# A change to a kernel

A Trainium2 kernel in raw Bass. Each change is traced through the code before it is run; then its result is given, and at the end why.

## The inputs

From the reference program:

~~~python
kernel_name = 'mk_perceiver_d2_seqx_r4_be23e5'
~~~

The reference program's inputs, by name, type and shape:

~~~text
x: float32 [32, 32, 256]
ctx_1024: float32 [32, 257, 256]
L0_xattn_w_q: float32 [256, 256]
L0_xattn_w_k: float32 [256, 256]
L0_xattn_w_v: float32 [256, 256]
L0_xattn_w_o: float32 [256, 256]
L0_xattn_b_o: float32 [256]
L0_attn_norm_w: float32 [256]
L0_attn_W_in: float32 [1024, 256]
L0_attn_conv_w: float32 [512, 1, 4]
L0_attn_conv_b: float32 [512]
L0_attn_W_x: float32 [192, 512]
L0_attn_W_dt: float32 [512, 64]
L0_attn_b_dt: float32 [512]
L0_attn_A_log: float32 [512, 64]
L0_attn_Dp: float32 [512]
L0_attn_W_out: float32 [256, 512]
L0_ffn_g1: float32 [256]
L0_ffn_g2: float32 [256]
L0_ffn_Wq: float32 [256, 256]
L0_ffn_Wkc: float32 [64, 256]
L0_ffn_Wvc: float32 [64, 256]
L0_ffn_Wo: float32 [256, 256]
L0_ffn_Wr: float32 [8, 256]
L0_ffn_expert_bias: float32 [8]
L0_ffn_sW1: float32 [256, 256]
L0_ffn_sW2: float32 [256, 256]
L0_ffn_sW3: float32 [256, 256]
L0_ffn_eW1: float32 [8, 256, 256]
L0_ffn_eW2: float32 [8, 256, 256]
L0_ffn_eW3: float32 [8, 256, 256]
L1_attn_Wq: float32 [256, 256]
L1_attn_Wk: float32 [256, 256]
L1_attn_Wv: float32 [256, 256]
L1_attn_conv_q: float32 [256, 4]
L1_attn_conv_k: float32 [256, 4]
L1_attn_conv_v: float32 [256, 4]
L1_attn_W_init: float32 [1, 16, 16, 16]
L1_attn_ln_gamma: float32 [16]
L1_attn_ln_beta: float32 [16]
L1_attn_Wg: float32 [256, 256]
L1_attn_Wo: float32 [256, 256]
L1_ffn_gate_w: float32 [256, 8]
L1_ffn_gate_b: float32 [8]
L1_ffn_w1: float32 [8, 256, 512]
L1_ffn_b1: float32 [8, 512]
L1_ffn_w2: float32 [8, 512, 256]
L1_ffn_b2: float32 [8, 256]
~~~

## The kernel

This version passes the check below. Parts that the changes do not touch are left out, as marked.

~~~python
from contextlib import ExitStack
import concourse.bass as bass
import numpy as np
from concourse import mybir
ALU = mybir.AluOpType
ACT = mybir.ActivationFunctionType
AX = mybir.AxisListType
F32 = mybir.dt.float32
BF16 = mybir.dt.bfloat16
U32 = mybir.dt.uint32
P = 128
B = 32
L = 32
T = B * L
D = 256
DC = D // P
HALF = 512
NH = T // HALF
TT = T // P
SK = 257
XH = 16
DK = D // XH
HPC = P // DK
DI = 512
IC = DI // P
NS = 64
KW = 4
E = 8
FH = 512
BIG = 1e30
NORMS = [(0, "xn", 2), (1, "mn", 2), (1, "mr", 0), (2, "fn", 2), (2, "fr", 0), (2, "f2", 0), (3, "dn", 2),
         (4, "tn", 2), (5, "gn", 2)]
# ... lines 33 to 43 stand in the diff
        self.nc, self.ctx, self.made, self.base = nc, ctx, {}, {}
        self.count = {}
        for stage, n, means in NORMS:
            if stage >= first:
                for kind, events in (("in", 1), ("mean", means), ("xc", means), ("sq", NH), ("var", NH), ("sd", NH), ("rec", NH), ("bc", NH),
                                     ("out", NH if means else NH * DC)):
                    self.add(f"{n}_{kind}", f"norm_{kind}", events)
        for stage, n, groups, a, d in DENSE:
# ... lines 52 to 58 stand in the diff
        total = self.count.get(shared, 0)
        self.base[name] = (shared, total)
        self.count[shared] = total + events
    def __getitem__(self, name):
        name = self.base.get(name, (name, 0))[0]
        if name not in self.made:
            self.made[name] = self.ctx.enter_context(self.nc.semaphore(name))
        return self.made[name]
    def at(self, name, n):
        return self[name], self.base.get(name, (name, 0))[1] + n
class Chain:
    def __init__(self, eng, sem):
        self.eng, self.sem, self.n = eng, sem, 0
    def link(self, ins):
        self.n += 1
        ins.then_inc(self.sem, 1)
        self.eng.wait_ge(self.sem, self.n)
# ... lines 76 to 80 left out
def build(nc, A, out, first=0, last=5):
    ctx = ExitStack()
    with ctx:
        S = Sems(nc, ctx, first)
        ar = ctx.enter_context(nc.sbuf_tensor("arena", [P, 51 * 1024], F32))
        ps = ctx.enter_context(nc.psum_tensor("ps", [P, 8, HALF], F32))
        vlast = nc.dram_tensor("vlast", (B, D), F32, kind="Internal").ap()
        dist = nc.dram_tensor("dist", (TT, P, SK), F32, kind="Internal").ap()
        def view(off, *shape):
            n = int(np.prod(shape))
            v = ar[:, off:off + n]
            if len(shape) == 1:
                return v
            names = "abcd"[:len(shape)]
            return v.rearrange(f"p ({' '.join(names)}) -> p {' '.join(names)}", **dict(zip(names, shape)))
        def bview(off, *shape):
            n = int(np.prod(shape))
            v = ar[:, off:off + (n + 1) // 2].bitcast(BF16)
            if len(shape) == 1:
                return v
            names = "abcd"[:len(shape)]
            return v.rearrange(f"p ({' '.join(names)}) -> p {' '.join(names)}", **dict(zip(names, shape)))
        K = 1024
        xT = view(0, DC, T)
        CONST = 44 * K
        EXTRA = 46 * K + 64
        ident = view(CONST, P)
        mean_w = view(CONST + 128, P)
        hmask = view(CONST + 256, HPC)
        ones = view(CONST + 264, 32)
        eps = view(CONST + 424, 4)
        identb = bview(CONST + 428, P)
# ... lines 113 to 117 left out
        def load(sp, name, *pairs, shared=None):
            if shared:
                S.add(name, shared, 16 * len(pairs))
            for dst, src in pairs:
                sp.dma_start(dst, src).then_inc(S[name], 16)
# ... lines 123 to 125 left out
        def dense_pe(pe, name, groups, owners, banks):
            nb = len(banks)
            for g, (rows, pairs) in enumerate(groups):
# ... lines 129 to 131 left out
                for k, (lhsT, rhs) in enumerate(pairs):
                    dst = ps[0:rows, banks[g % nb], 0:rhs.shape[-1]]
                    last_mm = nc.tensor.matmul(dst, lhsT, rhs, start=(k == 0), stop=(k == len(pairs) - 1))
# ... lines 135 to 137 left out
        def norm_pe(pe, name, src, sq, rms=False):
            if not rms:
                pe.wait_ge(*S.at(f"{name}_in", 1))
                for h in range(NH):
                    for c in range(DC):
                        mm = nc.tensor.matmul(ps[:, h, :], mean_w, half(src, c, h), start=(c == 0), stop=(c == 1))
# ... lines 144 to 152 left out
            for h in range(NH):
                pe.wait_ge(*S.at(f"{name}_rec", h + 1))
                for t in range(4 * h, 4 * h + 4):
                    mm = nc.tensor.transpose(ps[:, 2 + h, (t % 4) * P:(t % 4 + 1) * P],
                                             n_r[:, t:t + 1].broadcast_to([P, P]), ident)
                mm.then_inc(S[f"{name}_bc"], 1)
        def norm_act(act, name, src, sq, eps_n, rms=False):
            for h in range(NH):
# ... lines 161 to 164 left out
                nc.scalar.activation(sq[:, :, h * HALF:(h + 1) * HALF], src[:, :, h * HALF:(h + 1) * HALF],
# ... lines 166 to 170 left out
        def norm_dve(ch, name, src, xc, dst, rms=False, gain=None):
            dve = ch.eng
            if not rms:
                for h in range(NH):
                    dve.wait_ge(*S.at(f"{name}_mean", h + 1))
                    sl = slice(h * HALF, (h + 1) * HALF)
                    nc.vector.tensor_tensor(xc[:, :, sl], src[:, :, sl],
# ... lines 178 to 183 left out
            for h in range(NH):
                dve.wait_ge(*S.at(f"{name}_bc", h + 1))
                sl = slice(h * HALF, (h + 1) * HALF)
                if gain is None:
                    nc.vector.tensor_tensor(dst[:, :, sl], xc[:, :, sl],
                                            ps[:, 2 + h:3 + h, :].broadcast_to([P, DC, HALF]),
                                            ALU.mult).then_inc(S[f"{name}_out"], 1)
                else:
                    for c in range(DC):
                        nc.vector.scalar_tensor_tensor(out=dst[:, c, sl], in0=xc[:, c, sl],
                                                       scalar=gain[:, c:c + 1], in1=ps[:, 2 + h, :],
                                                       op0=ALU.mult, op1=ALU.mult).then_inc(S[f"{name}_out"], 1)
            dve.wait_ge(*S.at(f"{name}_out", NH if gain is None else NH * DC))
        x0 = dict(
            wq=view(20 * K, DC, D), wk=view(20 * K + 512, DC, D), wv=view(21 * K, DC, D), wo=view(21 * K + 512, DC, D),
            bo=view(22 * K, DC),
            slope=bview(22 * K + 16, 4, P), pos=bview(22 * K + 16 + 256, SK + 1),
            cl=view(37 * K, DC, B), vl=view(37 * K + 64, D),
            slope32=view(36 * K, 4, P), pos32=view(36 * K + 512, SK),
            dmask=view(22 * K + 512, HALF),
            ctx=[view(23 * K + 520 * j, DC, SK) for j in range(2)],
            kT=[view(25 * K + 520 * j, DC, SK) for j in range(2)],
            v=[view(27 * K + 512 * j, 2, D) for j in range(2)],
            v2=[view(28 * K + 256 * j, D) for j in range(2)],
            qb=[view(28 * K + 512 + 512 * j, HALF) for j in range(2)],
            p=[view(30 * K + 1040 * j, 4, SK) for j in range(2)],
# ... lines 210 to 214 left out
        def x_load(sp):
            load(sp, "ld_const", (ident, A["c_ident"]), (mean_w, A["c_mean"]), (hmask, A["c_hmask"]),
                 (ones, A["c_ones"]), (eps, A["c_eps"]),
                 (iota8, A["c_iota8"]), (xT, A["x"]))
        def x_loads(sp):
            load(sp, "ld_x", (x0["wq"], A["L0_xattn_w_q"]), (x0["wk"], A["L0_xattn_w_k"]),
                 (x0["wv"], A["L0_xattn_w_v"]), (x0["wo"], A["L0_xattn_w_o"]), (x0["bo"], A["L0_xattn_b_o"]), (x0["cl"], A["ctx_lastT"]),
                 (x0["slope32"][0:6], A["c_slope"]), (x0["pos32"][0:6], A["c_pos"]), (x0["dmask"], A["c_dmask"]), shared="loads")
            def ctx_load(b, j):
                sp.dma_start(x0["ctx"][j], A["ctxT"][:, :, bass.ds(b * SK, SK)]).then_inc(S[f"x_ctx{j}"], 16)
            def v2_load(b, j):
                sp.dma_start(x0["v2"][j][0:1], vlast[bass.ds(b, 1), :]).then_inc(S[f"x_v2{j}"], 16)
# ... lines 227 to 239 left out
        def x_pe(pe):
# ... lines 241 to 248 left out
                mm = nc.tensor.matmul(ps[0:B, 0, 0:D], x0["cl"][:, k, :], x0["wv"][:, k, :], start=(k == 0), stop=(k == 1))
            mm.then_inc(S["x_vl"], 1)
            def proj(b, j, i):
# ... lines 252 to 255 left out
                pe.wait_ge(*S.at(f"x_ctx{j}", 16 * (i + 1)))
# ... lines 257 to 266 left out
            def scores(b, j):
                pe.wait_ge(S["x_kev"], b + 1)
                pe.wait_ge(S["x_qblk"], 2 * b + 2)
# ... lines 270 to 277 left out
            def tail(b, j, i, vev):
                pe.wait_ge(S["x_norm"], b + 1)
                pe.wait_ge(S["x_vev"], vev)
                for t in range(3):
                    rows = min(P, SK - t * P)
# ... lines 283 to 317 left out
        def x_act(act):
            act.wait_ge(S["ld_const"], dma_n["ld_const"])
            norm_act(act, "xn", Xn, Xo, 0)
            def keys(b, j):
                act.wait_ge(S["x_k"], b + 1)
                nc.scalar.copy(x0["kT"][j], ps[:, 4:6, 0:SK]).then_inc(S["x_kev"], 1)
# ... lines 324 to 329 left out
            def turned(b):
                act.wait_ge(S["x_pt"], 3 * b + 1)
                act.wait_ge(S["x_or"], b + 1)
                nc.scalar.copy(x0["pT"][:, 0, :], ps[:, 4, :]).then_inc(S["x_pt0ev"], 1)
                act.wait_ge(S["x_pt"], 3 * b + 3)
                nc.scalar.copy(x0["pT2"][0:1, :], ps[0:1, 6, :]).then_inc(S["x_pt2ev"], 1)
# ... lines 336 to 349 left out
        def x_dve(ch):
# ... lines 351 to 360 left out
            nc.vector.tensor_copy(x0["vl"][0:B], ps[0:B, 0, 0:D]).then_inc(S["x_vlast"], 1)
            nc.vector.tensor_copy(x0["slope"][0:6], x0["slope32"][0:6]).then_inc(S["x_alibi"], 1)
            nc.vector.tensor_copy(x0["pos"][0:6, 0:SK], x0["pos32"][0:6]).then_inc(S["x_alibi"], 1)
# ... lines 364 to 366 left out
            def maxima(b, j):
                dve.wait_ge(S["x_s"], b + 1)
                nc.vector.tensor_reduce(x0["st"][j][:, 2, :], ps[:, 0:4, 0:SK], AX.X, ALU.max).then_inc(S["x_mx0"], 1)
# ... lines 370 to 372 left out
            def sums(b, j):
                dve.wait_ge(S["x_exp"], 4 * b + 4)
                nc.vector.reciprocal(x0["st"][j][:, 2, :], x0["st"][j][:, 1, :]).then_inc(S["x_rec"], 1)
            def outs(b):
# ... lines 377 to 381 left out
                nc.vector.tensor_reduce(Xo[:, :, bass.ds(b * L, L)],
                                        x0["om"].rearrange("p (c h q) -> p c q h", c=DC, h=HPC),
                                        AX.X, ALU.add).then_inc(S["x_or"], 1)
# ... lines 385 to 408 left out
        def x_pool(pool):
            pool.wait_ge(S["ld_const"], dma_n["ld_const"])
            pool.wait_ge(*S.at("xq_ev_d", 4))
            def qblk(b, j):
                if not isinstance(b, int) or b >= 2:
                    pool.wait_ge(S["x_s"], b - 1)
                for c in range(DC):
                    nc.gpsimd.tensor_tensor(
                        x0["qb"][j][:, c * 256:(c + 1) * 256].rearrange("p (h q) -> p h q", h=HPC),
                        Xq[:, c, bass.ds(b * L, L)].unsqueeze(1).broadcast_to([P, HPC, L]),
                        hmask.unsqueeze(2).broadcast_to([P, HPC, L]), ALU.mult).then_inc(S["x_qblk"], 1)
            def normed(b, j):
                pool.wait_ge(S["x_rec"], b + 1)
                nc.gpsimd.tensor_tensor(x0["p"][j], x0["p"][j],
                                        x0["st"][j][:, 2, :].unsqueeze(2).broadcast_to([P, 4, SK]),
                                        ALU.mult).then_inc(S["x_norm"], 1)
# ... lines 425 to 538 left out
        def m_act(act):
# ... lines 540 to 577 left out
            def c_copy(nn, par):
# ... lines 579 to 581 left out
                nc.scalar.copy(m_cb[:, par, :], ps[:, 6 + par, :]).then_inc(S["m_cc"], 1)
            def decay(w, slot, cp, n, h):
                if not isinstance(w, int) or w >= 4:
                    act.wait_ge(S["m_hs"], w - 3)
                for cc in range(2):
                    c = 2 * cp + cc
                    nc.scalar.activation(
                        m_da[:, slot, cc * HALF:(cc + 1) * HALF].rearrange("p (b t) -> p b t", t=L)[:, :, 1:L],
                        half(m_delta, c, h).rearrange("p (b t) -> p b t", t=L)[:, :, 1:L], ACT.Exp,
                        scale=m_a[:, c, bass.ds(n, 1)]).then_inc(S["m_dec"], 1)
# ... lines 592 to 607 left out
        def m_dve(ch):
# ... lines 609 to 626 left out
            for h in range(NH):
# ... lines 628 to 633 left out
                nc.vector.scalar_tensor_tensor(out=p, in0=p, scalar=LOG1P[0], in1=e,
                                               op0=ALU.add, op1=ALU.mult).then_inc(S["m_log"], 1)
# ... lines 636 to 645 left out
            def scans(w, n0):
                for cp in range(2):
# ... lines 648 to 650 left out
                    nc.vector.tensor_tensor_scan(m_h[:, sl, :], m_da[:, sl, :], m_h[:, sl, :], 0.0,
                                                 ALU.mult, ALU.add).then_inc(S["m_hs"], 1)
            for h in range(NH):
# ... lines 654 to 663 left out
                for c in range(IC):
                    nc.vector.scalar_tensor_tensor(out=half(m_xm, c, h), in0=half(m_u, c, h),
                                                   scalar=m_dp[:, c:c + 1], in1=ps[:, c, :],
                                                   op0=ALU.mult, op1=ALU.add).then_inc(S["my_ev"], 1)
# ... lines 668 to 672 left out
        def m_pool(pool):
            pool.wait_ge(*S.at("mn_out", 2))
            nc.gpsimd.tensor_tensor(xT, xT, U[1], ALU.add).then_inc(S["m_res"], 1)
            nc.gpsimd.memset(m_da.rearrange("p a t -> p (a t)"), 0.0).then_inc(S["m_ready"], 1)
            for h in range(NH):
# ... lines 678 to 681 left out
                nc.gpsimd.tensor_tensor(m_delta[:, :, sl], m_delta[:, :, sl], m_p[:, :, sl],
                                        ALU.add).then_inc(S["m_delta"], 1)
# ... lines 684 to 727 left out
        def route_dve(ch, n, R, renorm):
# ... lines 729 to 760 left out
            v.tensor_tensor(R["e1"], R["e1"], R["e2"], ALU.add).then_inc(S[n + "_cm"], 1)
            dve.wait_ge(S[n + "_cT"], 1)
            ln(v.tensor_copy(R["cT"][0:E, :], ps[0:E, 5:7, :].rearrange("p a b -> p (a b)")))
        def route_parts(ch, n, R):
            rest, part = R["cT"], R["part"]
# ... lines 766 to 774 left out
        def route_pool(pool, n, R, stage_in):
            pool.wait_ge(*S.at(stage_in, 1))
            nc.gpsimd.memset(R["part"].rearrange("p k t -> p (k t)"), 0.0).then_inc(S[n + "_zero"], 1)
# ... lines 778 to 798 left out
        def f_load(sp):
# ... lines 800 to 803 left out
            sp.dma_start(f_w13[1], A["L0_ffn_sW13"]).then_inc(S["fe_wt1"], 16)
            sp.dma_start(f_w2[1], A["L0_ffn_sW2"]).then_inc(S["fe_wt1"], 16)
# ... lines 806 to 817 left out
        def f_pe(pe):
# ... lines 819 to 844 left out
            def turn(t):
                pe.wait_ge(S["f_norm"], t + 1)
                for hd in range(4):
                    mm = nc.tensor.transpose(ps[:, 4 + t % 2, hd * P:(hd + 1) * P], f_S[t % 2][:, hd, :], ident)
                mm.then_inc(S["f_pt"], 1)
                pe.wait_ge(S["f_ptev"], t + 1)
                if t >= 2:
                    pe.wait_ge(S["f_oev"], 2 * t - 2)
                nc.tensor.matmul(ps[:, 6 + t % 2, :], f_v[:, t, :], f_pT[t % 2], start=True,
                                 stop=True).then_inc(S["f_pv"], 1)
            pe.wait_ge(S["f_vev"], 2)
            sc(0)
            for t in range(TT):
                if t + 1 < TT:
                    sc(t + 1)
                turn(t)
# ... lines 861 to 866 left out
            def up(v, h, j, e):
                for f in range(2):
                    for part in range(2):
                        if not isinstance(v, int) or v or f:
                            pe.wait_ge(S[("fe_sa", "fe_sb")[part]], 2 * v + f)
                        for k in range(DC):
                            mm = nc.tensor.matmul(ps[:, 4 + part, :],
                                                  f_w13[j][:, k, part * D + f * P:part * D + (f + 1) * P],
                                                  half(U[2], k, h), start=(k == 0), stop=(k == 1))
                        mm.then_inc(S["fe_ab"], 1)
                    if f == 0 and e is not None:
                        if not isinstance(v, int) or v >= 2:
# ... lines 879 to 889 left out
            up(0, 0, 1, None)
            up(1, 1, 1, None)
            down(0, 0, 1, True, False)
            def expert_pair(i, first_pair):
                for j in range(2):
                    v = 4 * i + 2 + 2 * j
                    pe.wait_ge(*S.at(f"fe_wt{j}", 32 * i + 32 + 32 * j))
                    up(v, 0, j, 2 * i + j)
                    down(v - 1, 1, 1 - j, first_pair and j == 0, False)
                    up(v + 1, 1, j, 2 * i + j)
                    down(v, 0, j, False, False)
            expert_pair(0, True)
            with pe.Fori(1, E // 2) as i:
                expert_pair(i, False)
            down(2 * E + 1, 1, 1, False, True)
        def f_act(act):
# ... lines 906 to 908 left out
            for n in range(2):
                act.wait_ge(S["f_v"], n + 1)
                nc.scalar.copy(f_v[:, 4 * n:4 * n + 4, :].rearrange("p a b -> p (a b)"), ps[:, 6 + n, :])\
                    .then_inc(S["f_vev"], 1)
            for t in range(TT + 1):
# ... lines 914 to 919 left out
                if t >= 1:
# ... lines 921 to 923 left out
                    nc.scalar.copy(f_pT[(t - 1) % 2], ps[:, 4 + (t - 1) % 2, :]).then_inc(S["f_ptev"], 1)
# ... lines 925 to 927 left out
            def gate(r, f):
                act.wait_ge(S["fe_ab"], 2 * r + 1)
                if not isinstance(r, int) or r >= 2:
# ... lines 931 to 934 left out
            with act.Fori(1, E + 1) as i:
                for r in range(4):
                    gate(4 * i + r, r % 2)
        def f_dve(ch):
            dve = ch.eng
            norm_dve(ch, "fn", xT, U[1], U[1])
# ... lines 941 to 943 left out
            for g in range(6):
                dve.wait_ge(*S.at("fq_mm", g + 1))
                dst = half(f_q, g // 2, g % 2) if g < 4 else f_k[:, (g - 4) * HALF:(g - 3) * HALF]
                nc.vector.tensor_scalar(dst, ps[:, g, :], 0.125 if g < 4 else 1.0, None,
                                        ALU.mult).then_inc(S["fq_ev_d"], 1)
            def soft(t):
# ... lines 950 to 953 left out
                nc.vector.tensor_tensor(f_S[t % 2].rearrange("p (o c) k -> p o c k", o=2),
                                        ps[:, 2 * (t % 2):2 * (t % 2) + 2, 0:2 * P].rearrange("p o (c k) -> p o c k", c=2),
                                        f_neg.unsqueeze(1).unsqueeze(1).broadcast_to([P, 2, 2, P]), ALU.add).then_inc(S["f_sm"], 1)
                dve.wait_ge(S["f_sm"], t + 1)
                ch.link(nc.vector.tensor_reduce(st[:, 2, :], f_S[t % 2], AX.X, ALU.max))
# ... lines 959 to 968 left out
            for g in range(4):
                m, h = g // 2, g % 2
                dve.wait_ge(*S.at("fw_mm", g + 1))
                ch.link(nc.vector.tensor_tensor(half(U[1], m, h), half(U[1], m, h),
                                                ps[:, (0, 1, 6, 7)[g], :], ALU.add))
# ... lines 974 to 977 left out
            def product(v, r, h, f, e):
# ... lines 979 to 982 left out
                if not isinstance(v, int) or v >= 2:
                    dve.wait_ge(S["fe_w2"], v - 1)
                if e:
                    dve.wait_ge(S["fe_c"], v - 1)
                    ins = nc.vector.tensor_tensor(f_h[h][:, f, :], f_sb, ps[:, 6 + h, :], ALU.mult)
# ... lines 988 to 994 left out
            with dve.Fori(1, E + 1) as i:
# ... lines 996 to 1000 left out
            for g in range(4):
                ch.link(nc.vector.tensor_tensor(half(xT, g // 2, g % 2), half(xT, g // 2, g % 2),
                                                ps[:, g, :], ALU.add))
        def heads_out(dve, t):
            dve.wait_ge(S["f_pv"], t + 1)
            for o in range(2):
                r = slice(64 * o, 64 * o + 64)
                nc.vector.tensor_copy(f_o[r, :, t * P:(t + 1) * P],
                                      ps[r, 6 + t % 2, :].rearrange("p (o c q) -> p o c q", c=2, o=2)[:, o, :, :])\
                    .then_inc(S["f_oev"], 1)
        def f_pool(pool):
            route_pool(pool, "fr", f_R, "fn_in")
            for t in range(TT):
                pool.wait_ge(S["f_rec"], t + 1)
                nc.gpsimd.tensor_tensor(f_S[t % 2], f_S[t % 2],
                                        f_st[t % 2][:, 2, :].unsqueeze(2).broadcast_to([P, 4, P]),
                                        ALU.mult).then_inc(S["f_norm"], 1)
            pool.wait_ge(*S.at("f2_in", 1))
            nc.gpsimd.tensor_tensor(xT, xT, U[1], ALU.add).then_inc(S["f_res"], 1)
        IP = SK + 1
# ... lines 1021 to 1028 stand in the diff
        d_D = view(17 * K, L, SK)
        d_t = view(25 * K + 256, L, SK)
        d_from = bview(34 * K, L, 2, IP)
        d_up = bview(17 * K, L, IP)
        d_V = bview(21 * K + 256, L, IP)
# ... lines 1034 to 1080 stand in the diff
            for g in range(TT):
                for k in range(DC):
                    mm = nc.tensor.matmul(ps[:, 4, g:g + 1], U[2][:, k, g * P:(g + 1) * P], ones[:, 0:1],
                                          start=(k == 0), stop=(k == 1))
# ... lines 1085 to 1102 stand in the diff
                for j in range(2):
                    tile(2 * i + j, j, i)
            for n in range(L):
                pe.wait_ge(S["d_v"], n + 1)
                j = L - 1 - n
                for t, rows in enumerate(ROWS):
                    mm = nc.tensor.transpose(
                        ps[0:rows, t, :].bitcast(BF16)[:, j * B:(j + 1) * B],
# ... lines 1111 to 1160 stand in the diff
            nc.vector.tensor_scalar(d_m2, U[1], -2.0, None, ALU.mult).then_inc(S["d_m2"], 1)
# ... lines 1162 to 1168 stand in the diff
                                        ALU.max).then_inc(S["d_clip"], 1)
            clip(0, 0)
            clip(1, 1)
            with dve.Fori(1, TT // 2) as i:
                for j in range(2):
                    clip(2 * i + j, j)
            R = d_R[0:B]
            ch.link(nc.vector.memset(R[:, 0, :], BIG))
            ch.link(nc.vector.memset(R[:, 0, 0:1], 0.0))
            ch.link(nc.vector.memset(R[:, 1:L + 1, 0:1], BIG))
            dve.wait_ge(S["d_back"], 16)
            with dve.Fori(0, L) as j:
                prev = R[:, bass.ds(j, 1), :].rearrange("p a i -> p (a i)")
                cur = R[:, bass.ds(j + 1, 1), :].rearrange("p a i -> p (a i)")
                nc.vector.tensor_tensor(d_min[0:B], prev[:, 1:IP], prev[:, 0:SK], ALU.min).then_inc(S["d_fwd"], 1)
                dve.wait_ge(S["d_fwd"], 2 * j + 1)
                nc.vector.tensor_tensor_scan(cur[:, 1:IP], d_min[0:B],
                                             d_D[0:B, bass.ds(j, 1), :].rearrange("p a i -> p (a i)"), BIG,
                                             ALU.min, ALU.add).then_inc(S["d_fwd"], 1)
                dve.wait_ge(S["d_fwd"], 2 * j + 2)
            cd, cu, cl = R[:, 0:L, 0:SK], R[:, 1:L + 1, 0:SK], R[:, 0:L, 1:IP]
            t = d_t[0:B]
            lf, dg, up = d_from[0:B, :, 0], d_from[0:B, :, 1], d_up[0:B]
            ch.link(nc.vector.tensor_tensor(t, cd, cu, ALU.min))
            nc.vector.tensor_tensor(lf[:, :, IP - 1:0:-1], cl, t, ALU.is_lt).then_inc(S["d_choice"], 1)
            dve.wait_ge(S["d_choice"], 1)
            ch.link(nc.vector.tensor_tensor(t, cl, cu, ALU.min))
            nc.vector.tensor_tensor(dg[:, :, IP - 1:0:-1], cd, t, ALU.is_le).then_inc(S["d_choice"], 1)
            dve.wait_ge(S["d_choice"], 2)
            ch.link(nc.vector.memset(up[:, :, 0:1], 0.0))
            nc.vector.scalar_tensor_tensor(out=up[:, :, 1:IP], in0=lf[:, :, 1:IP], scalar=0.0, in1=dg[:, :, 1:IP],
                                           op0=ALU.is_equal, op1=ALU.is_gt).then_inc(S["d_choice"], 1)
            E_, VD = d_E[0:B], d_VD[0:B]
            ch.link(nc.vector.memset(E_, 0.0))
# ... lines 1203 to 1208 stand in the diff
                    return x[:, bass.ds(j, 1), :].rearrange("p a i -> p (a i)")
                v = col(d_V[0:B])
                nc.vector.tensor_tensor_scan(v[:, 0:SK], col(up)[:, 0:SK], E_[:, 0:SK], 0.0,
                                             ALU.mult, ALU.add).then_inc(S["d_v"], 1)
                dve.wait_ge(S["d_v"], n + 1)
                nc.vector.tensor_tensor(VD[:, :, 1:IP], v[:, 0:SK].unsqueeze(1).broadcast_to([B, 2, SK]),
                                        d_from[0:B, bass.ds(j, 1), :, 1:IP].rearrange("p a s i -> p (a s) i"),
                                        ALU.mult).then_inc(S["d_bw"], 1)
# ... lines 1217 to 1236 stand in the diff
            with pool.Fori(1, TT // 2) as i:
                for j in range(2):
                    slot(2 * i + j, j)
        t_raw = [U[2], U[3], U[4]]
        t_g = U[5]
        t_x = [U[6], U[7], U[8]]
        t_sq = [U[9], U[10]]
        t_v = view(22 * K, TT, D)
        t_o = view(24 * K, TT, D)
        t_osq = view(18 * K, TT, D)
        t_qm = [view(26 * K + 2048 * j, DC, HPC, P) for j in range(2)]
        t_S = [view(30 * K + 2048 * j, XH, P) for j in range(2)]
        t_w = [view(34 * K + 512 * n, DC, D) for n in range(5)]
# ... lines 1250 to 1254 left out
        t_rep = view(39 * K, 2, TT, D)
        t_st = view(37 * K + 544, 2, TT * XH)
        def t_load(sp):
            sp.wait_ge(*S.at("tn_in", 1))
            load(sp, "ld_t", *((t_w[n], A["L1_attn_W" + x]) for n, x in enumerate("qkvgo")), (t_cw, A["L1_attn_conv"]),
                 (t_W0, A["L1_attn_W_init"]), (t_tril, A["c_tril"]),
                 (t_gam, A["L1_attn_ln_gamma"]), (t_bet, A["L1_attn_ln_beta"]), shared="loads")
        def t_pe(pe):
            norm_pe(pe, "tn", xT, U[2])
# ... lines 1264 to 1276 left out
            for g in range(8):
# ... lines 1278 to 1280 left out
                for t in range(4 * h, 4 * h + 4):
                    mm = nc.tensor.transpose(ps[:, g % 4, (t % 4) * P:(t % 4 + 1) * P],
                                             t_rep[:, n, t, c * P:(c + 1) * P], ident)
                mm.then_inc(S["t_nrm"], 1)
            pe.wait_ge(S["t_silu"], 6)
            for t in range(TT):
                for c in range(DC):
                    o = (t % 2) * D + c * P
                    mm = nc.tensor.transpose(ps[:, 4 + (t // 2 + 1) % 4, o:o + P], t_x[2][:, c, t * P:(t + 1) * P], ident)
# ... lines 1290 to 1318 left out
            for t in range(TT):
                for c in range(DC):
                    mm = nc.tensor.transpose(ps[:, 2 * c + t // 4, (t % 4) * P:(t % 4 + 1) * P],
                                             t_o[:, t, c * P:(c + 1) * P], ident)
# ... lines 1323 to 1326 left out
        def t_act(act):
            norm_act(act, "tn", U[1], U[2], 0)
            for g in range(16):
                n, m, h = g // 4, (g // 2) % 2, g % 2
                act.wait_ge(*S.at("tp_mm", g + 1))
                dst = (t_raw + [t_g])[n]
                nc.scalar.copy(half(dst, m, h), ps[:, g % 8, :]).then_inc(S["tp_ev_a"], 1)
# ... lines 1334 to 1343 left out
            for n in range(4):
                act.wait_ge(S["t_vT"], n + 1)
                nc.scalar.copy(t_v[:, 2 * n:2 * n + 2, :].rearrange("p a b -> p (a b)"), ps[:, 4 + (n + 1) % 4, :])\
                    .then_inc(S["t_vev"], 1)
            for t in range(TT):
                act.wait_ge(S["t_om"], t + 1)
                nc.scalar.copy(t_o[:, t, :], ps[:, 4 + t % 2, 0:D]).then_inc(S["t_oev"], 1)
# ... lines 1351 to 1355 left out
        def t_dve(ch):
            dve, ln = ch.eng, ch.link
            v = nc.vector
            norm_dve(ch, "tn", xT, U[1], U[1])
            dve.wait_ge(*S.at("ld_t", dma_n["ld_t"]))
            for n in range(6):
# ... lines 1362 to 1364 left out
                x3, y3 = (z.rearrange("p (b t) -> p b t", t=L) for z in (x, y))
                ln(v.scalar_tensor_tensor(out=y, in0=x, scalar=t_cw[:, w, c, KW - 1:KW], in1=x,
                                          op0=ALU.mult, op1=ALU.add))
                for s in range(1, KW):
                    ins = v.scalar_tensor_tensor(out=y3[:, :, s:], in0=x3[:, :, :L - s],
                                                 scalar=t_cw[:, w, c, KW - 1 - s:KW - s], in1=y3[:, :, s:],
                                                 op0=ALU.mult, op1=ALU.add)
# ... lines 1372 to 1396 left out
            ln(v.tensor_reduce(t_st[:, 0, :], o4, AX.X, ALU.add))
# ... lines 1398 to 1400 left out
            v.tensor_reduce(t_st[:, 0, :], q4, AX.X, ALU.add).then_inc(S["t_var"], 1)
# ... lines 1402 to 1405 left out
            v.tensor_tensor(o4, o4, t_bet.unsqueeze(1).broadcast_to([P, G, DK]), ALU.add).then_inc(S["t_ln"], 1)
# ... lines 1407 to 1443 left out
        def g_pe(pe):
# ... lines 1445 to 1448 left out
            def up(v, h, j, e):
# ... lines 1450 to 1537 left out
        def _(sp):
# ... lines 1539 to 1542 left out
            sp.dma_start(out, xT).then_inc(S["stored"], 16)
# ... lines 1544 to 1664 left out
~~~

## The check

Each version is built for the chip and then run in the instruction-level simulator with its race detector on. The run must end, and the outputs must be finite and agree with the reference within bounds. A version can fail by a data race, a semaphore race, a deadlock, NaN or inf, wrong values, a read of memory that it has not written, or a refusal by the build. The simulator fills memory that was never written with NaN and refuses most reads of bytes that still belong to an earlier tile. The race detector takes semaphore waits and drains, with what follows from them, as order. Queue order serves between TensorE's matmuls and transposes, except in the row-tile case below; on another engine it does not order a compute instruction's write after an earlier compute instruction's read, whatever the distance. It also counts as data races, when nothing orders them, two engines on one PSUM bank and 32-partition quadrant, reads included; two matmuls from different row tiles of one tiling mode into one bank and quadrant; and two Pool instructions in which different Q7 cores both read or both write the same 16 partitions, the cores being counted from each operand's start partition. A wait on an engine's compute instruction covers its earlier compute instructions. Most reads of SBUF or PSUM bytes last written under another tensor's name are refused, padding included.

## Change 1, to the kernel above

~~~diff
--- before.py
+++ after.py
@@ -33,11 +33,13 @@
 DENSE = [(0, "xq", 4, 0, 4), (0, "xw", 4, 0, 0), (1, "mi", 8, 0, 8), (1, "mc", 8, 8, 0),
          (1, "mx", 4, 4, 0), (1, "md", 8, 8, 0), (1, "mz", 8, 8, 0),
          (1, "mo", 4, 0, 0), (2, "fq", 6, 0, 6), (2, "fw", 4, 0, 0), (4, "tp", 16, 16, 0), (4, "to", 4, 0, 0)]
-SLOTS = ([(0, f"slot_ctx{j}", f"x_ctx{j}", 16 * (B // 2)) for j in range(2)]
+SHARED = ([(0, f"slot_ctx{j}", f"x_ctx{j}", 16 * (B // 2)) for j in range(2)]
          + [(0, f"slot_row{j}", f"x_v2{j}", 16 * (B // 2)) for j in range(2)]
+         + [(0, f"tile_{n}", f"x_{n}", B) for n in ("qblk", "norm", "rec")]
          + [(2, f"slot_wt{j}", f"fe_wt{j}", 32 * (E // 2 + j)) for j in range(2)]
-         + [(3, f"slot_ctx{j}", f"d_ctx{j}", 16 * TT) for j in range(2)]
+         + [(3, f"slot_ctx{j}", f"d_ctx{j}", 16 * (TT // 2)) for j in range(2)]
          + [(3, f"slot_row{j}", f"d_out{j}", 16 * (TT // 2)) for j in range(2)]
+         + [(3, "tile_qblk", "d_ms", TT), (3, "tile_norm", "d_tm", TT), (3, "tile_rec", "d_add", TT)]
          + [(5, f"slot_wt{j}", f"ge_wt{j}", 48 * (E // 2)) for j in range(2)])
 class Sems:
     def __init__(self, nc, ctx, first):
@@ -52,7 +54,7 @@
             if stage >= first:
                 for kind, events in (("mm", groups), ("ev_a", a), ("ev_d", d)):
                     self.add(f"{n}_{kind}", f"dense_{kind}", events)
-        for stage, shared, n, events in SLOTS:
+        for stage, shared, n, events in SHARED:
             if stage >= first:
                 self.add(n, shared, events)
     def add(self, name, shared, events):
@@ -1021,8 +1023,9 @@
         d_m2 = U[3]
         d_xs = [view(34 * K + 256 * j, DC, P) for j in range(2)]
         SL = 4
-        d_ctx = [view(EXTRA + 520 * j, DC, SK) for j in range(SL)]
-        d_sq = [view(EXTRA + 2080 + 520 * j, DC, SK) for j in range(SL)]
+        d_ctx = [view(26 * K + 2080 * j, DC, SL * SK) for j in range(2)]
+        d_sq = [view(EXTRA + 2080 * j, DC, SL * SK) for j in range(2)]
+        d_ss = [view(31 * K + 1040 * j, SL * SK) for j in range(2)]
         d_dt = [view(39 * K + 260 * j, SK) for j in range(2)]
         d_bb = view(40 * K, TT)
         d_R = view(8 * K, L + 1, IP)
@@ -1034,47 +1037,40 @@
         d_min = view(42 * K + 640, SK)
         d_E, d_VD = view(42 * K + 640, IP), view(33 * K + 300, 2, IP)
         d_M = view(8 * K, 3, B, L)
-        CT = 4
         RT = -(-SK // 3)
         ROWS = (RT, RT, SK - 2 * RT)
-        d_ct = [view(26 * K + 768 * j, 3, D) for j in range(CT)]
+        d_ct = [view(26 * K + 3072 * j, SL, 3, D) for j in range(2)]
+        d_ms = [view(12 * K + 384 * j, 3, P) for j in range(2)]
+        d_tm = [view(13 * K + 256 * j, D) for j in range(2)]
         def d_load(sp):
             sp.wait_ge(*S.at("dn_in", 1))
-            def ctx_load(b, j):
-                sp.dma_start(d_ctx[j], A["ctxT"][:, :, bass.ds(b * SK, SK)]).then_inc(S[f"d_ctx{j}"], 16)
+            def ctx_load(g, j):
+                sp.dma_start(d_ctx[j], A["ctxT"][:, :, bass.ds(g * (SL * SK), SL * SK)]).then_inc(S[f"d_ctx{j}"], 16)
             def keep(g, j):
                 sp.wait_ge(S["d_sqrt"], g + 1)
                 sp.dma_start(dist[bass.ds(g, 1)].rearrange("a p i -> (a p) i"), d_dt[j]).then_inc(S[f"d_out{j}"], 16)
-            for b in range(SL):
-                ctx_load(b, b)
-            def ahead(g, j):
-                for bi in range(SL):
-                    sp.wait_ge(S["d_ab"], SL * g + bi + 1)
-                    ctx_load(SL * g + SL + bi, bi)
-                if j is not None:
-                    keep(g - 1, j)
-            ahead(0, None)
-            ahead(1, 0)
-            with sp.Fori(1, TT // 2 - 1) as i:
-                ahead(2 * i, 1)
-                ahead(2 * i + 1, 0)
-            ahead(TT - 2, 1)
+            ctx_load(0, 0)
+            ctx_load(1, 1)
+            with sp.Fori(1, TT // 2) as i:
+                for j in range(2):
+                    sp.wait_ge(S["d_ab"], 2 * i + j - 1)
+                    ctx_load(2 * i + j, j)
+                    keep(2 * i + (j - 2), j)
             keep(TT - 2, 0)
             keep(TT - 1, 1)
             for j in range(2):
                 sp.wait_ge(*S.at(f"d_out{j}", 16 * TT // 2))
             sp.dma_start(d_D[0:B].rearrange("p j i -> p (j i)"),
                          dist.rearrange("g (s j) i -> (g s) (j i)", j=L)).then_inc(S["d_back"], 16)
-            def rows(b, j):
-                sp.dma_start(d_ct[j][0:RT], A["ctx_rows"][:, bass.ds(b, 1)].rearrange("p a t d -> p (a t) d"))\
-                    .then_inc(S[f"d_rows{j}"], 16)
+            def rows(g, j):
+                sp.dma_start(d_ct[j][0:RT], A["ctx_rows"][:, bass.ds(g * SL, SL)]).then_inc(S[f"d_rows{j}"], 16)
             sp.wait_ge(S["d_choice"], 3)
-            for j in range(CT):
-                rows(j, j)
-            with sp.Fori(1, B // CT) as i:
-                for j in range(CT):
-                    sp.wait_ge(S["d_exp"], CT * i + j - CT + 1)
-                    rows(CT * i + j, j)
+            rows(0, 0)
+            rows(1, 1)
+            with sp.Fori(1, TT // 2) as i:
+                for j in range(2):
+                    sp.wait_ge(S["d_exp"], 2 * i + j - 1)
+                    rows(2 * i + j, j)
         def d_pe(pe):
             norm_pe(pe, "dn", xT, U[2])
             pe.wait_ge(S["d_tsq"], 1)
@@ -1085,18 +1081,19 @@
             mm.then_inc(S["d_bb"], 1)
             def tile(g, j, i):
                 pe.wait_ge(S["d_xs"], g + 1)
+                pe.wait_ge(*S.at(f"d_ctx{j}", 16 * i + 16))
                 if not isinstance(g, int) or g >= 2:
                     pe.wait_ge(S["d_clip"], g - 1)
-                for bi in range(4):
-                    b = 4 * g + bi
-                    pe.wait_ge(S["d_sq"], b + 1)
+                for bi in range(SL):
+                    own = slice(bi * SK, (bi + 1) * SK)
                     dst = ps[32 * bi:32 * bi + 32, j, 0:SK]
                     for k in range(DC):
-                        nc.tensor.matmul(dst, ones, d_sq[bi][:, k, :], start=(k == 0), stop=False)
-                    for k in range(DC):
-                        mm = nc.tensor.matmul(dst, d_xs[j][:, k, 32 * bi:32 * bi + 32], d_ctx[bi][:, k, :],
-                                              start=False, stop=(k == 1))
-                    mm.then_inc(S["d_ab"], 1)
+                        nc.tensor.matmul(dst, d_xs[j][:, k, 32 * bi:32 * bi + 32], d_ctx[j][:, k, own],
+                                         start=(k == 0), stop=False)
+                    if bi == 0:
+                        pe.wait_ge(S["d_ss"], g + 1)
+                    mm = nc.tensor.matmul(dst, ones, d_ss[j][:, own], start=False, stop=True)
+                mm.then_inc(S["d_ab"], 1)
             tile(0, 0, 0)
             tile(1, 1, 0)
             with pe.Fori(1, TT // 2) as i:
@@ -1111,50 +1108,77 @@
                         d_V[0:B, j, t * RT:t * RT + rows],
                         identb[0:B, 0:B])
                 mm.then_inc(S["d_vT"], 1)
-            pe.wait_ge(S["d_mev"], 3)
-            def expand(b, j, i):
+            def turn(g, j):
+                pe.wait_ge(*S.at("d_tm", g + 1))
+                if not isinstance(g, int) or g >= 2:
+                    pe.wait_ge(*S.at("d_add", g - 1))
+                for c in range(DC):
+                    mm = nc.tensor.transpose(ps[:, 6 + j, c * P:(c + 1) * P], d_tm[j][:, c * P:(c + 1) * P], ident)
+                mm.then_inc(S["d_tr"], 1)
+            def expand(g, j, i):
+                pe.wait_ge(*S.at("d_ms", g + 1))
                 pe.wait_ge(S[f"d_rows{j}"], 16 * i + 16)
-                if not isinstance(b, int) or b >= 2:
-                    pe.wait_ge(S["d_add"], b - 1)
-                for c in range(DC):
+                if not isinstance(g, int) or g >= 2:
+                    pe.wait_ge(*S.at("d_tm", g - 1))
+                for bi in range(SL):
                     for t, rows in enumerate(ROWS):
-                        mm = nc.tensor.matmul(ps[:, 4 + j % 2, c * L:(c + 1) * L],
-                                              d_ct[j][0:rows, t, c * P:(c + 1) * P],
-                                              d_M[0:rows, t, bass.ds(b, 1), :].rearrange("p a j -> p (a j)"),
+                        mm = nc.tensor.matmul(ps[32 * bi:32 * bi + 32, 4 + j, 0:D],
+                                              d_ms[j][0:rows, t, 32 * bi:32 * bi + 32], d_ct[j][0:rows, bi, t, :],
                                               start=(t == 0), stop=(t == 2))
                 mm.then_inc(S["d_exp"], 1)
-            for j in range(CT):
-                expand(j, j, 0)
-            with pe.Fori(1, B // CT) as i:
-                for j in range(CT):
-                    expand(CT * i + j, j, i)
+            expand(0, 0, 0)
+            expand(1, 1, 0)
+            turn(0, 0)
+            with pe.Fori(1, TT // 2) as i:
+                for j in range(2):
+                    expand(2 * i + j, j, i)
+                    turn(2 * i + (j - 1), 1 - j)
+            turn(TT - 1, 1)
         def d_act(act):
             norm_act(act, "dn", U[1], U[2], 0)
             act.wait_ge(*S.at("dn_out", 2))
             nc.scalar.activation(U[2], U[1], ACT.Square).then_inc(S["d_tsq"], 1)
-            def squares(b, j, g):
-                act.wait_ge(*S.at(f"d_ctx{j}", 16 * g + 16))
-                if not isinstance(b, int) or b >= SL:
-                    act.wait_ge(S["d_ab"], b - SL + 1)
+            def squares(g, j, i):
+                act.wait_ge(*S.at(f"d_ctx{j}", 16 * i + 16))
+                if not isinstance(g, int) or g >= 2:
+                    act.wait_ge(S["d_ss"], g - 1)
                 nc.scalar.activation(d_sq[j], d_ctx[j], ACT.Square).then_inc(S["d_sq"], 1)
             def root(g, j):
                 act.wait_ge(S["d_clip"], g + 1)
                 nc.scalar.activation(d_dt[j], d_dt[j], ACT.Sqrt).then_inc(S["d_sqrt"], 1)
-            def tile(g):
-                for bi in range(SL):
-                    squares(SL * g + bi, bi, g)
-            tile(0)
-            tile(1)
+            squares(0, 0, 0)
+            squares(1, 1, 0)
             root(0, 0)
             with act.Fori(1, TT // 2) as i:
                 for j in range(2):
-                    tile(2 * i + j)
-                    root(2 * i + j - 1, 1 - j)
+                    squares(2 * i + j, j, i)
+                    root(2 * i + (j - 1), 1 - j)
             root(TT - 1, 1)
             act.wait_ge(S["d_vT"], L)
             for t, rows in enumerate(ROWS):
                 nc.scalar.copy(d_M[0:rows, t].rearrange("p b j -> p j b"),
                                ps[0:rows, t, :].bitcast(BF16).rearrange("p (j b) -> p j b", j=L)).then_inc(S["d_mev"], 1)
+            act.wait_ge(S["d_mev"], 3)
+            def path(g, j):
+                nc.scalar.copy(d_ms[j][0:RT].rearrange("p t (b q) -> p t b q", q=L),
+                               d_M[0:RT, :, bass.ds(g * SL, SL), :]).then_inc(S["d_ms"], 1)
+            def evict(g, j):
+                act.wait_ge(S["d_exp"], g + 1)
+                if not isinstance(g, int) or g >= 2:
+                    act.wait_ge(S["d_tr"], g - 1)
+                nc.scalar.copy(d_tm[j], ps[:, 4 + j, 0:D]).then_inc(S["d_tm"], 1)
+            path(0, 0)
+            path(1, 1)
+            evict(0, 0)
+            path(2, 0)
+            evict(1, 1)
+            path(3, 1)
+            with act.Fori(1, TT // 2 - 1) as i:
+                for j in range(2):
+                    evict(2 * i + j, j)
+                    path(2 * i + j + 2, j)
+            evict(TT - 2, 0)
+            evict(TT - 1, 1)
         def d_dve(ch):
             dve = ch.eng
             norm_dve(ch, "dn", xT, U[1], U[1])
@@ -1162,7 +1186,7 @@
             dve.wait_ge(S["d_bb"], 1)
             ch.link(nc.vector.tensor_copy(d_bb, ps[:, 4, 0:TT]))
             def clip(g, j):
-                dve.wait_ge(S["d_ab"], 4 * g + 4)
+                dve.wait_ge(S["d_ab"], g + 1)
                 if not isinstance(g, int) or g >= 2:
                     dve.wait_ge(*S.at(f"d_out{j}", 8 * (g - j)))
                 nc.vector.tensor_scalar(d_dt[j], ps[:, j, 0:SK], d_bb[:, bass.ds(g, 1)], 0.0, ALU.add,
@@ -1203,6 +1227,7 @@
             ch.link(nc.vector.memset(VD[:, 1, 0:1], 0.0))
             ch.link(nc.vector.memset(E_[:, 0:1], 1.0))
             dve.wait_ge(S["d_choice"], 3)
+            ch.link(nc.vector.memset(d_M[64:96, 2].rearrange("p b j -> p (b j)"), 0.0))
             with dve.Fori(0, L) as n:
                 j = (L - 1) - n
                 def col(x):
@@ -1217,20 +1242,22 @@
                 dve.wait_ge(S["d_bw"], 2 * n + 1)
                 nc.vector.tensor_tensor(E_[:, 0:SK], VD[:, 0, 1:IP], VD[:, 1, 0:SK], ALU.add).then_inc(S["d_bw"], 1)
                 dve.wait_ge(S["d_bw"], 2 * n + 2)
-            def add(b, j):
-                dve.wait_ge(S["d_exp"], b + 1)
-                dst = xT[:, :, bass.ds(b * L, L)]
-                nc.vector.tensor_tensor(dst, dst, ps[:, 4 + j, 0:DC * L].rearrange("p (c j) -> p c j", c=DC),
+            def add(g, j):
+                dve.wait_ge(S["d_tr"], g + 1)
+                dst = xT[:, :, bass.ds(g * P, P)]
+                nc.vector.tensor_tensor(dst, dst, ps[:, 6 + j, 0:D].rearrange("p (c j) -> p c j", c=DC),
                                         ALU.add).then_inc(S["d_add"], 1)
-            with dve.Fori(0, B // 2) as i:
+            with dve.Fori(0, TT // 2) as i:
                 for j in range(2):
                     add(2 * i + j, j)
-            dve.wait_ge(S["d_add"], B)
+            dve.wait_ge(*S.at("d_add", TT))
         def d_pool(pool):
             def slot(g, j):
                 if not isinstance(g, int) or g >= 2:
-                    pool.wait_ge(S["d_ab"], 4 * g - 4)
+                    pool.wait_ge(S["d_ab"], g - 1)
                 nc.gpsimd.tensor_copy(d_xs[j], d_m2[:, :, bass.ds(g * P, P)]).then_inc(S["d_xs"], 1)
+                pool.wait_ge(S["d_sq"], g + 1)
+                nc.gpsimd.tensor_tensor(d_ss[j], d_sq[j][:, 0, :], d_sq[j][:, 1, :], ALU.add).then_inc(S["d_ss"], 1)
             pool.wait_ge(S["d_m2"], 1)
             slot(0, 0)
             slot(1, 1)
~~~

### Trace

1. Hunks, in order:
   - `SLOTS` becomes `SHARED`. It adds `tile_qblk`, `tile_norm`, `tile_rec`, each credited with `B` = 32 events by stage 0, then `d_ms`, `d_tm`, `d_add` with TT = 8 each. `d_ctx{j}` becomes 16*4.
   - Buffers: `d_ctx` x2 at 26K, `d_sq` x2 at EXTRA, `d_ss` at 31K, `d_ct` at 26K, `d_ms` at 12K, `d_tm` at 13K.
   - SP: one context load per group of 4 batches, and grouped row loads.
   - PE: `tile` multiplies by `ones` last, on `d_ss`. `expand` writes banks 4+j by column tile, and `turn` transposes into banks 6+j. The wait `d_mev` 3 leaves PE.
   - ACT: `squares` per group, `path`, `evict`.
   - DVE: `clip` waits g+1, a memset on `d_M[64:96, 2]`, `add` per group.
   - Pool: `d_ss` add.

2. Space, in floats. `d_ctx` holds 2*4*257 = 2056: 26624-28680 and 28704-30760. `d_ss` holds 1028: 31744-32772 and 32784-33812, below `d_xs` at 34816. `d_sq` ends at 47168+2080+2056 = 51304, under 52224. `d_ct` runs 26624-32768. `d_ms` runs 12288-13056 and `d_tm` 13312-13824, both above `d_M`, which ends at 11264. No overlap is live here: `d_t` (25856-34080) is written after `d_back` and last read before `d_choice` 3, for which `rows` waits.

3. Does the context ring hold? Load g=2 waits `d_ab` 1, meaning PE finished tile 0. ACT's square of slot 0 precedes that through `d_sq`, Pool's `d_ss` and PE's wait `d_ss` g+1. Load 7 (i=3, j=1) waits `d_ab` 6, which is tile 5. `squares(g)` waits `d_ss` g-1, so Pool has read `d_sq[j]`. Pool waits `d_ab` g-1 before rewriting `d_xs` and `d_ss`. Counts agree for g = 2, 5 and 7.

4. Does the new accumulation keep its group? `start=(k == 0)` opens each 32-partition quadrant, a second matmul follows, then `ones` with start False. The Trainium skill's PSUM page makes the first_mm zero region one bank times the quadrants written, so bi = 0..3 do not clear each other. The sum is -2xc plus the column norm, and only the rounding order changes.

5. `clip` and `keep`: `clip(2)` waits `d_out0` at 8*2 = 16. SP issues `keep(0)` in trip i=1 after `d_ab` 1, so there is no cycle. The tail keeps 6 and 7, and four increments per slot give 64, as waited.

6. Is row 85 of `d_M[:, 2]` written before `path` reads rows 0:86? The ACT copy covers 0:85 for t=2. The memset on partitions 64:96 covers row 85 and is linked before the `d_v` increments, which lead through PE's `d_vT` to ACT. That read is initialised and ordered.

7. Does each renamed semaphore start at the base the code assumes? `add` sets `self.base[name] = (shared, total)` from declared events.
   - `x_norm`: `normed` increments once per b, total 32, declared 32.
   - `x_rec`: `sums` increments once per b, total 32, declared 32.
   - `x_qblk`: `for c in range(DC): ... .then_inc(S["x_qblk"], 1)` increments twice per b. The consumer agrees: `pe.wait_ge(S["x_qblk"], 2 * b + 2)`. At b=31 that wait is 64, so the total is 64 while the table declares 32.

8. So the base of `d_ms` is 32, while `tile_qblk` really holds 64 when stage 3 begins. PE's `pe.wait_ge(*S.at("d_ms", g + 1))` becomes 33 for g=0, 34 for g=1 and 40 for g=7. All of these are below 64, so none waits for ACT's `path`, whose increments take the count from 64 to 72.

9. Could another line order PE's read of `d_ms[0]` after ACT's `path(0, 0)`? Before `expand(0, 0, 0)` PE has issued the last transpose with `d_vT` and has no wait on `d_mev`; the diff removes `pe.wait_ge(S["d_mev"], 3)`. The `d_rows0` wait of 16 comes from SP, which waits only on `d_choice` 3, long before the 32 backward trips end. Nothing there depends on ACT's copy. ACT needs `d_vT` 32, three copies out of PSUM, the `d_mev` wait and then the `path` copy, while PE can begin its matmuls at once. PE reads `d_ms[0]` while or before ACT writes it, with no edge between them.

10. Middle trip: `expand(4)` waits `d_tm` 3, whose base is right, giving `evict(2)`. ACT issues `path(4)` after `evict(2)`, so this wait does not cover `path(4)` either. The fault therefore recurs and is not confined to the start.

11. Could this end first as a hang? PE's order expand 0, expand 1, turn 0, expand 2, turn 1 matches ACT's evict 0, path 2, evict 1, path 3. `evict(2)` needs `d_tr` 1, issued before `expand(2)`. `add` feeds `d_add`, whose base is right. No cycle appears. The premature threshold only lets PE run ahead.

12. Could it be named a semaphore race? The 33rd increment came from Pool long before and is already observed through PE's own earlier wait for 64. That wait is stably met; ACT's increments begin at 65, after stage 0 has been consumed. The missing order concerns the bytes of `d_ms`.

13. Would NaN or an unwritten read come first? Which earlier stages wrote floats 12288-13056 on partitions 32-85 lies in left-out lines. Whatever the bytes hold, the accesses are unordered.

14. Remaining layout: `evict` copies [P, D] from bank 4+j, and two transposes give channels by (b, j), matching `xT[:, :, bass.ds(g * P, P)]`. Banks 6 and 7 are guarded by `d_add` g-1. This part closes.

15. Forecast: the certain fault is the base of `d_ms`, short by 32 because `x_qblk` counts 64. PE's matmuls on `d_ms` will be unordered with ACT's copies into it, and the race detector should report this at the first `expand`. Stale or wrong values would only follow.

Verdict before the run: it fails with a data race (chance of passing: 4 in 100).

### Result

The version failed with a data race.

~~~text
RaceCondition: Single-core race (core 0)
WRITE(arena) without proper synchronization with prior op READ(arena) which is PE instruction #3279, but this WRITE is only synchronized with PE instructions through #3278.
Prior Instruction I-4402 :  PE Matmult wait:S[d_rows0]>=16 out=[dt.float32@ps_set+2048:[[4096, 32], [1, 256]]] in=[dt.float32@arena_set+26624:[[52224, 86], [1, 256]], dt.float32@arena_set+12288:[[52224, 86], [1, 32]]] start_tensor_calc=True stop_tensor_calc=False tile_size=(128, 32) tile_position=(0, 0) 
Current Instruction I-2258 : ACT TensorCopy wait:S[d_mev]>=3 out=[dt.float32@arena_set+12288:[[52224, 86], [1, 384]]] in=[dt.float32@arena_set+8192:[[52224, 86], [1024, 3], [1, 128]]]  update:S[tile_qblk]++1
~~~

## Trying a fix

Steps 7 to 9 found this fault. PE #3279 is bank 4's first `expand` matmul, reading `d_ms[0]` at 12288 and waiting on `d_rows0` at 16. ACT's I-2258 is `path(0, 0)`, incrementing `tile_qblk`. Stage 0 must be credited with 64 `x_qblk` events.

~~~diff
--- before.py
+++ after.py
@@ -36,5 +36,5 @@
 SHARED = ([(0, f"slot_ctx{j}", f"x_ctx{j}", 16 * (B // 2)) for j in range(2)]
          + [(0, f"slot_row{j}", f"x_v2{j}", 16 * (B // 2)) for j in range(2)]
-         + [(0, f"tile_{n}", f"x_{n}", B) for n in ("qblk", "norm", "rec")]
+         + [(0, f"tile_{n}", f"x_{n}", B * k) for n, k in (("qblk", DC), ("norm", 1), ("rec", 1))]
          + [(2, f"slot_wt{j}", f"fe_wt{j}", 32 * (E // 2 + j)) for j in range(2)]
          + [(3, f"slot_ctx{j}", f"d_ctx{j}", 16 * (TT // 2)) for j in range(2)]
~~~

The base of `d_ms` becomes 64, so `expand(0)` waits for 65, the increment of `path(0, 0)`. Each later `path` follows an `evict` that waits for the matmuls on its slot. `x_norm` and `x_rec` stay at 32. The order expand 0, expand 1, turn 0, expand 2 still matches ACT's without a cycle. The remaining risk is a fault in the last phase, which the first race hid, or a left-out line. Chance of passing: 88 in 100.

The patched version passed the check.

The run confirms that crediting stage 0 with 64 `x_qblk` events closes the race, and that this race hid no second fault that the check finds; the patched version was not run on a chip. The patch cures the fault and gives up no part of the change. The fix's sentence "Each later `path` follows an `evict`" is false of `path(1, 1)`, which runs before `evict(0, 0)` and needs none, being its slot's first write.

## Why change 1 failed

The deciding rule comes from the code of `Sems.add`: the events declared for the names that come earlier on a shared semaphore must add up to their real increments, because the sum is the later name's base. Before the change `x_qblk` had its own semaphore, and PE waited for `d_mev` 3 before reading the path.

A chip could be harmed too: the Trainium skill's architecture page says engines run in parallel and synchronise only through semaphores, and this one is already past its threshold, so PE can multiply stale bytes.

The trace in hindsight. The forecast was right, and steps 7 to 9 decided it.

A phrase in step 9 is false: SP "waits only on `d_choice` 3". Before that wait, SP's queue also passes the two `d_out` waits of 64 and earlier `d_sqrt` and `d_ab` waits; none depends on `path`, so the conclusion stands.

The result settles step 13's doubt, which rested on left-out lines: the race was reported first, not an unwritten read. Step 11's order of `expand`, `turn`, `evict` and `path` ran to the end in the patched version without a hang. Step 10's recurrence was not run, since the failing version stopped earlier.

To carry over. When a change puts several names on one semaphore with computed bases, recount each earlier name's real increments, inner loops included, against its declared events; too small a count lets later waits pass early, and too large a count makes them wait too long or for ever.
